# A change to a kernel

A Trainium2 kernel in raw Bass. Each change is traced through the code before it is run; then its result is given, and at the end why.

## The inputs

From the reference program:

~~~python
kernel_name = 'mk_seq_postln_d1_jaxref_r4_3487b8'
~~~

The reference program's inputs, by name, type and shape:

~~~text
L0_attn_x: float32 [8, 512, 256]
L0_attn_c_attn_w: float32 [768, 256]
L0_attn_c_attn_b: float32 [768]
L0_attn_q2l_w: float32 [32, 16]
L0_attn_q2l_b: float32 [32]
L0_attn_kv2l_w: float32 [32, 16]
L0_attn_kv2l_b: float32 [32]
L0_attn_l2o_w: float32 [16, 32]
L0_attn_l2o_b: float32 [16]
L0_attn_wqk_w: float32 [32, 32]
L0_attn_wqk_b: float32 [32]
L0_attn_cproj_w: float32 [256, 256]
L0_attn_cproj_b: float32 [256]
L0_ffn_norm_g: float32 [256]
L0_ffn_norm_b: float32 [256]
L0_ffn_slot_g: float32 [256]
L0_ffn_slot_b: float32 [256]
L0_ffn_scale: float32 [1]
L0_ffn_slot_embeds: float32 [16, 64, 256]
L0_ffn_Wg: float32 [16, 256, 512]
L0_ffn_bg: float32 [16, 512]
L0_ffn_Wu: float32 [16, 256, 512]
L0_ffn_bu: float32 [16, 512]
L0_ffn_Wd: float32 [16, 512, 256]
L0_ffn_bd: float32 [16, 256]
~~~

## The kernel

This version passes the check below. Parts that the changes do not touch are left out, as marked.

~~~python
import concourse.bass as bass
from concourse import mybir
B, T, C = 8, 512, 256
H, HD, L = 16, 16, 32
E, S, F, DO = 16, 64, 512, 256
P = 128
GH = P // L
G = H // GH
NT = T // P
NC = C // P
NS = E * S // P
NF = F // P
NP = E // 2
TERMS = 3
KS_ROWS = TERMS * L
EPS = 1e-5
SCALE = float(L) ** -0.5
MASKED = -1e30
RSQRT_MAGIC = 1597463007.0
NEWTON = 3
RING = 3
QUAD = 4
GROUP_SLOTS = 8
SPAN = G * GROUP_SLOTS
MAX_UNITS = ((0, 0, 4), (1, 0, 4), (2, 0, 2), (2, 2, 2), (3, 0, 2), (3, 2, 2))
EXP_UNITS = ((0, 0, 2), (0, 2, 2), (1, 0, 2), (1, 2, 2), (2, 0, 4), (3, 0, 4))
EXP_LAST = (1, 3, 4, 5)
STACK = tuple((n, h) for n in range(TERMS) for h in range(GH))
STACK_SHARES = (STACK[0::2], STACK[1::2])
SHARED_STACKS = 1
ROPE_TURNED = (("sin", 0, 0),)
EARLY_FILLERS = 8
FILLERS = {("lat", 0, 0): 4}
PV_WITH = (1, 1, 3, 3)
UNIT_SLOTS = GROUP_SLOTS / len(MAX_UNITS)
PE_AT = {"lat": -20.25, "wqk": -9.25, "max": 0.0, "neg": 11.0, "exp": 13.25, "v": 14.55, "pv": 15.75, "yT": 28.75, "yTT": 53.5, "cproj": 58.5, "wv": -10.384, "seT": 5.624}
ACT_AT = {"stack": -9.0, "xth": -30.5, "lat": -22.0, "khi": -12.85, "qhi": -9.6, "neg": 9.57, "exp": 11.74, "y": 22.25, "yTT": 52.85, "apply": 76.25, "wlat": -30.402, "senorm": -2.024, "seT": 7, "seh": 9.429}
DVE_AT = {"xtl": -32.0, "blat": -28.9, "kvrows": -28.8, "slotg": -28.781, "shuffle": -21.3, "cos": -17.25, "qlo": -10.0, "max": -3.11, "negmax": 6.05, "v": 11.5, "yT": 26.15, "cproj": 55.1, "ln": 56.75, "wlat": -30.314, "wv": -17.071, "sestat": -23.24, "sescale": -7.5, "sel": 9.985}
POOL_AT = {"sin": -26.06, "add": -23.69, "klo": -21.92, "mask": 2.69, "bias": 42.5}
SP_AT = {"xt": -52.5, "x": 28.5, "stack": -22.15, "store": 83.25}
PE_EARLY = {("lat", 0, 1): -11.099, ("lat", 0, 2): -6.473, ("lat", 0, 3): 2.93, ("wqk", 0, 0): -9.817, ("wqk", 0, 1): -5.784, ("wqk", 0, 2): 5.42, ("v", 0): 14.309}
ACT_EARLY = {("lat", 0, 1): -17.39, ("lat", 0, 2): -6.025, ("lat", 0, 3): 2.059, ("khi", 0, 0): -14.377, ("khi", 0, 1): -5.841, ("khi", 0, 2): 5.453, ("qhi", 0, 0): -13.3, ("qhi", 0, 1): -4.402, ("qhi", 0, 2): 4.692, ("xth", 1): 1.5, ("stack", 0, 0): -6.105}
DVE_EARLY = {("shuffle", 0, 0): -18.709, ("shuffle", 0, 1): -12.839, ("shuffle", 0, 2): -6.098, ("cos", 0, 0): -18.483, ("cos", 0, 1): -8.794, ("cos", 0, 2): 0.11, ("qlo", 0, 0): -11.852, ("qlo", 0, 1): -3.193, ("qlo", 0, 2): 3.507, ("xtl", 1): 0.126, ("v", 0): 11.369}
POOL_EARLY = {("sin", 0, 0): -27.356, ("sin", 0, 1): -14.142, ("sin", 0, 2): -12.276, ("add", 0, 0): -20.727, ("add", 0, 1): -14.137, ("add", 0, 2): -5.746, ("klo", 0, 0): -20.699, ("klo", 0, 1): -12.957, ("klo", 0, 2): -2.743}
SP_EARLY = {("stack", 0, 0): -23.836, ("stack", 0, 1): -10.032, ("stack", 0, 2): -1.655}
def order(at, front=(), last=(), join=(), early={}):
    todo = []
    def add(slot, step):
        todo.append((early.get(step, slot + at[step[0]]), len(todo), step))
# ... lines 50 to 97 left out
PE_FRONT = (
# ... lines 99 to 101 left out
ACT_FRONT = (
# ... lines 103 to 105 left out
DVE_FRONT = (
# ... lines 107 to 109 left out
POOL_FRONT = (
    ("lo", 0, 0), ("lo", 0, 1), ("sum", 0, 0), ("lo", 0, 2), ("zl", 1), ("lo", 0, 3), ("sum", 0, 1),
)
SP_FRONT = (("c2", 0, 0), ("c2", 0, 1), ("slots", -1, 1), ("z", 2), ("slots", 0, 0), ("c2", 0, 2), ("c2", 0, 3))
PE_LAST = (
    ("topT", 0), ("c2", 0, 0), ("sumT", -1, 1), ("topB", 0), ("sumB", -1, 1), ("slots", -1, 1), ("c2", 0, 1), ("slots", 0, 0),
    ("sumT", 0, 0), ("slots", 0, 1), ("sumB", 0, 0), ("c2", 0, 2), ("sumT", 0, 1), ("c2", 0, 3), ("sumB", 0, 1),
)
ACT_LAST = (
    ("c2", 0, 0), ("e", 0, 0), ("e", 0, 1), ("sumB", -1, 1), ("e", 0, 2), ("c2", 0, 1), ("e", 0, 3), ("weight", 0, 1),
    ("weight", 0, 2), ("weight", 0, 3), ("early", 0), ("sumB", 0, 0), ("c2", 0, 2), ("late", 0), ("c2", 0, 3), ("sumB", 0, 1),
)
DVE_LAST = (
    ("topT", 0), ("sumT", -1, 1), ("sub", 0, 0), ("sub", 0, 1), ("sub", 0, 2), ("sub", 0, 3), ("slots", -1, 1), ("weight", 0, 1),
    ("sumT", 0, 0), ("weight", 0, 2), ("early", 0), ("slots", 0, 0), ("late", 0), ("sumT", 0, 1), ("slots", 0, 1),
)
POOL_LAST = (
    ("lo", 0, 0), ("lo", 0, 1), ("sum", 0, 0), ("lo", 0, 2), ("lo", 0, 3), ("sum", 0, 1),
)
SP_LAST = (("weight", 0, 1), ("weight", 0, 2), ("weight", 0, 3), ("early", 0), ("slots", -1, 1), ("slots", 0, 0), ("weight", 1, 0),
           ("c2", 0, 0), ("c2", 0, 1), ("c2", 0, 2), ("c2", 0, 3), ("slots", 0, 1))
PE_JOIN = (20, 8, 4, 3, 1)
ACT_JOIN = (11, 7, 4, 2, 1, 1, 1, 1, 1, 1, 1, 1, 1, 1, 1, 1, 1, 1, 1, 1, 1, 1, 1, 1, 1, 1, 1, 1, 1, 1, 1, 1, 1, 1, 1, 1, 1)
DVE_JOIN = (5, 4, 4, 3, 2, 2)
SP_JOIN = (5, 4, 2, 2, 2, 2, 2, 2, 2, 2, 2, 1, 1, 1)
POOL_JOIN = ()
LAST_SLOTS = {("slots", B - 1, 0): 0, ("sumT", B - 1, 0): 1, ("slots", B - 1, 1): 2, ("sumB", B - 1, 0): 1, ("c2", B - 1, 2): 3, ("sumT", B - 1, 1): 1,
              ("c2", B - 1, 3): 3, ("sumB", B - 1, 1): 1}
PAIR_STEPS = ("lat", "max", "exp", "v", "yTT", "cproj", "wv", "seT", "zT", "s1", "topT", "topB", "sumT", "sumB", "c2", "slots")
MISC_STEPS = ("wqk", "neg", "yT")
def block_kernel(nc, a, out):
    f32, f32r, bf16, i32 = mybir.dt.float32, mybir.dt.float32r, mybir.dt.bfloat16, mybir.dt.int32
    ALU, ACT, AX = mybir.AluOpType, mybir.ActivationFunctionType, mybir.AxisListType
    pe_steps = order(PE_AT, PE_FRONT, PE_LAST, PE_JOIN, PE_EARLY)
    slot_of, turn_of, FILLS = fills(pe_steps)
    misc_no = {s: n for n, s in enumerate(s for s in pe_steps if s[0] in MISC_STEPS)}
    x1_dram = nc.dram_tensor("x1_dram", (B, P, NT * C), f32).ap()
    z_dram = nc.dram_tensor("z_dram", (B, P, NT * C), f32).ap()
    c2_dram = nc.dram_tensor("c2_dram", (B, P, NS * T), f32).ap()
    sl_dram = nc.dram_tensor("sl_dram", (E, P, NC, B, S), f32).ap()
    KB = 1024
    at = [(nc.sbuf_base + 63) // 64 * 64]
    def place(name, shape, dt, offset=None):
        size = 2 if dt == bf16 else 4
        for n in shape[1:]:
            size *= n
        size = (size + 31) // 32 * 32
        base = at[0] if offset is None else offset
        if offset is None:
            at[0] += size
        assert base + size <= nc.sbuf_usable_end, (name, base + size)
        return nc.alloc_sbuf_tensor_at(name, shape, dt, offset=base)
# ... lines 162 to 248 left out
    def rows_of(i):
        s1s.append(place(f"s1s{i}", [P, NT, E * S], f32))
        c1.append(place(f"c1{i}", [P, NT, E * S], f32))
    def dispatch_of(i):
        dh.append(place(f"dh{i}", [P, NT, 512], f32r))
        dl.append(place(f"dl{i}", [P, NT, 512], f32r))
# ... lines 255 to 262 left out
    sls = [place(f"sls{i}", [P, NC, 512], f32) for i in range(2)]
# ... lines 264 to 266 left out
    wg, wu, wd, sl = ([place(f"{n}0", shape, f32)] for n, shape in
                      (("wg", [P, NC, F]), ("wu", [P, NC, F]), ("wd", [P, NF, DO]), ("sl", [P, NC, B * S])))
# ... lines 269 to 278 left out
    wdh, wdl = ([place(f"{n}0", [P, NF, DO], f32r)] for n in ("wdh", "wdl"))
# ... lines 280 to 307 left out
    ring = [nc.alloc_psum_tensor(f"ring{r}", [P, 2, 512], f32) for r in range(RING)]
    tail = nc.alloc_psum_tensor("tail", [P, 2, 512], f32)
    misc, ybank = tail[:, 0, :], tail[:, 1, :]
    pairs = ring + [tail]
    sem = nc.alloc_semaphore
# ... lines 313 to 318 left out
    pair_drained = [sem(f"pair_drained{r}") for r in range(QUAD)]
# ... lines 320 to 323 left out
    cosed, shuffled, sined, roped = sem("cosed"), sem("shuffled"), sem("sined"), sem("roped")
    q_high, k_high, k_low = sem("q_high"), sem("k_high"), sem("k_low")
    stacked = [sem(f"stacked{g}") for g in range(G)]
    max_placed = [sem(f"max_placed{g}") for g in range(G)]
    neg_ready = sem("neg_ready")
    masked = sem("masked")
    ln_ready, applied = sem("ln_ready"), sem("applied")
    x1_stored, z_stored = sem("x1_stored"), sem("z_stored")
    dve_chain = sem("dve_chain")
    z_loaded = [sem(f"z_loaded{i}") for i in range(2)]
    z_high, z_low, xn_high, xn_low = sem("z_high"), sem("z_low"), sem("xn_high"), sem("xn_low")
    s1_max, rows_ready = sem("s1_max"), sem("rows_ready")
    topped, shifted, e_made, d_low, summed = (sem(n) for n in ("topped", "shifted", "e_made", "d_low", "summed"))
    c2_stored, sl_stored = [sem(f"c2_stored{k}") for k in range(4)], [sem(f"sl_stored{h}") for h in range(2)]
    waited = sem("waited")
    w_loaded = [[sem(f"w_loaded{i}_{k}") for k in range(4)] for i in range(2)]
    bias_loaded = [sem(f"bias_loaded{i}") for i in range(2)]
    w_high, w_low, w_low_pool = sem("w_high"), sem("w_low"), sem("w_low_pool")
    early_high, wd_low = sem("early_high"), sem("wd_low")
    gated, hid_high, hid_low = sem("gated"), sem("hid_high"), sem("hid_low")
    down_filled, down_drained = sem("down_filled"), sem("down_drained")
    eo_placed = [sem(f"eo_placed{i}") for i in range(2)]
    c2_loaded = [[sem(f"c2_loaded{i}_{k}") for k in range(NS // 2)] for i in range(2)]
    x1_loaded = [sem(f"x1_loaded{i}") for i in range(2)]
    c2_used = sem("c2_used")
    acc_filled, acc_drained = [sem(f"acc_filled{i}") for i in range(2)], [sem(f"acc_drained{i}") for i in range(2)]
    scale_ready, out_ready = sem("scale_ready"), sem("out_ready")
    out_stored = [sem(f"out_stored{i}") for i in range(2)]
    def slot(step):
        return slot_of[step]
    def fill_count(step, done=1):
        return turn_of[step] + done
    def misc_count(step, done=1):
        return misc_no[step] + done
    def last_read(engine, g):
        read = ("exp", B - 1, g, len(EXP_UNITS) - 1)
        engine.wait_ge(pair_filled[slot(read)], fill_count(read))
    def stack_rows(engine, g, n, h):
        rows = slice(h * L, (h + 1) * L)
        parts = (slice(1, 3), slice(0, 4, 2), slice(1, 4, 2))[n]
        engine.dma_start(fp(qks[n * L:(n + 1) * L, g, :, h, :]), fp(stg[g % 2][rows, parts, :])).then_inc(stacked[g], 16)
    def group(b, g, done=1):
        return b * G + g + done
    def bcast(ap, shape):
        return ap.to_broadcast(shape)
    def heads_of(tile, heads, n):
        if heads == 2:
            return tile[:, :, 0:n]
        return tile[:, :, :].rearrange("p k s -> p (k s)")[:, 0:heads * n].rearrange("p (h n) -> p h n", n=n)
    FIRST_SPLITS = (1, 2, 3, 0)
    READY = (B - 1) * S
    GBD_DVE, LOW_DVE, BLAT_DVE, ROWS_DVE, STAT_DVE, WV_DVE = 1, 5, 9, 11, 15, 16
    SE_DVE = WV_DVE + 2 + 3 * NEWTON + 1
    MASK_READY, POOL_SETUP = 8, 10
    IN_LAT, IN_SMALL, IN_ROPE, IN_SG, IN_SE, IN_TAIL = 5, 7, 2, 3, 1, 4
    ATTN_CHAIN, COMBINE_CHAIN = G + G + 3 + 1 + 3 * NEWTON, 13
    CHAIN = B * ATTN_CHAIN + B * 2
    cos2, sin2 = (bcast(t[:, :].unsqueeze(1), [P, 2, T]) for t in (cos, sin))
    GU_FIRST = (slot(("slots", B - 1, 1)) + 1) % RING
    GU_FILLS = [len(range((r - GU_FIRST) % RING, 2 * NF, RING)) for r in range(RING)]
    gu_filled = [sem(f"gu_filled{r}") for r in range(RING)]
    gu_drained = [sem(f"gu_drained{r}") for r in range(RING)]
    def gu_slot(i, f):
        return (i * NF + f + GU_FIRST) % RING
    def gu_count(p, i, f, done=1):
        r = gu_slot(i, f)
        return p * GU_FILLS[r] + (i * NF + f) // RING + done
    acc = ((ring[gu_slot(1, 1)], tail), (ring[gu_slot(1, 2)], ring[gu_slot(1, 3)]))
    last_down = ring[gu_slot(1, 2)]
    EARLY = 3
    HALVES = (range(0, NT // 2), range(NT // 2, NT))
    def mm3(dst, lh, ll, rh, rl, first, last):
        nc.tensor.matmul(dst, lh, rh, start=first, stop=False)
        nc.tensor.matmul(dst, ll, rh, start=False, stop=False)
        return nc.tensor.matmul(dst, lh, rl, start=False, stop=last)
    def fp(ap):
        return ap.bitcast(f32)
    def first(p):
        return isinstance(p, int) and p == 0
    def apart(engine):
        engine.sem_inc(waited, 1)
    def repeat(engine, round_, n):
        round_(0)
        with engine.Fori(1, n) as i:
            round_(i)
    with nc.Block() as block:
        @block.sync
        def _(sp):
            def x_t(b):
                sp.dma_start(xt[b % 2][:, :, :], a["x_t"][b, :, :].rearrange("(c p) t -> p c t", p=P)).then_inc(xt_loaded[b % 2], 16)
# ... lines 414 to 422 left out
            sp.dma_start(l2b[:, :], a["l2o_bias"]).then_inc(in_small, 16)
            sp.dma_start(se[:, :, :], a["slots"].rearrange("(n p) d -> p n d", p=P)).then_inc(in_se, 16)
            x_t(1)
            sp.dma_start(cw[:, :, :], a["cproj_t"].rearrange("(c p) n -> p c n", p=P)).then_inc(in_tail, 16)
# ... lines 427 to 429 left out
            def load_z(b):
                sp.wait_ge(z_stored, (b + 1) * 16)
                sp.dma_start(z[b % 2][:, :, :], z_dram[b, :, :]).then_inc(z_loaded[b % 2], 16)
            def load_weight(p, i, k):
                e = 2 * p + i
                dst, src = (
                    (sl[i], sl_dram[e, :, :, :, :].rearrange("p c b s -> p c (b s)")),
                    (wg[i], a["wg"][e, :, :].rearrange("(c p) f -> p c f", p=P)),
                    (wu[i], a["wu"][e, :, :].rearrange("(c p) f -> p c f", p=P)),
                    (wd[i], a["wd"][e, :, :].rearrange("(c p) f -> p c f", p=P)),
                )[k]
                sp.dma_start(dst[:, :, :], src).then_inc(w_loaded[i][k], 16)
            def load_bias(p, i):
                e = 2 * p + i
                sp.dma_start(bias_e[i][:, :], a["bias_e"][e, :, :]).then_inc(bias_loaded[i], 16)
                sp.dma_start(bdb[i][:, :], bcast(a["bd"][e, :, :], [P, DO])).then_inc(bias_loaded[i], 16)
            for st in order(SP_AT, SP_FRONT, SP_LAST, SP_JOIN, SP_EARLY):
# ... lines 447 to 456 left out
                elif name == "stack":
# ... lines 458 to 460 left out
                    if b:
                        done = ("exp", b - 1, g, len(EXP_UNITS) - 1)
                        sp.wait_ge(pair_filled[slot(done)], fill_count(done))
                    for n, h in STACK_SHARES[0] if group(b, g, 0) < SHARED_STACKS else STACK:
                        stack_rows(sp, g, n, h)
# ... lines 466 to 472 left out
                            sp.wait_ge(pair_filled[slot(read)], fill_count(read))
                        load_z(b)
                    else:
                        sp.wait_ge(pair_filled[slot(("zT", b - 2))], fill_count(("zT", b - 2)))
                        sp.wait_ge(z_low, b - 1)
                        load_z(b)
                    if b == B - 1:
                        sp.wait_ge(x1_stored, B * 16)
                        for k in range(1, 4):
                            load_weight(0, 1, k)
                        for i in range(2):
                            load_bias(0, i)
                elif name == "c2":
                    n = st[2]
                    sp.wait_ge(pair_drained[slot(st)], fill_count(st))
                    sp.dma_start(c2_dram[b, :, 2 * n * T:2 * (n + 1) * T], c2s[n][:, :, :]).then_inc(c2_stored[n], 16)
                elif name == "early":
                    sp.wait_ge(sl_stored[0], (B - 1) * NC * 16)
                    sp.dma_start(sl[0][:, :, 0:READY], sl_dram[0, :, :, 0:B - 1, :].rearrange("p c b s -> p c (b s)")).then_inc(w_loaded[0][0], 16)
                elif name == "weight":
                    if st == ("weight", 0, 1):
                        read = ("s1", B - 1, NT - 1)
                        sp.wait_ge(pair_filled[slot(read)], fill_count(read))
                    elif st[2] == 0:
                        sp.wait_ge(sl_stored[0], B * NC * 16)
                    load_weight(0, b, st[2])
                elif name == "slots":
                    h = st[2]
                    sp.wait_ge(pair_drained[slot(st)], fill_count(st))
                    for d in range(NC):
                        dst = sl_dram[h * (E // 2):(h + 1) * (E // 2), :, d, b, :].rearrange("e p s -> p e s")
                        sp.dma_start(dst, sls[h][:, d, :].rearrange("p (e s) -> p e s", s=S)).then_inc(sl_stored[h], 16)
            def reload(p, i):
                n = 2 * p + i
                for count, k in ((1, 0), (2, 1)):
                    sp.wait_ge(w_low, 3 if first(p) and i == 0 else 3 * n + count)
                    apart(sp)
                    load_weight(p + 1, i, k)
                if not (first(p) and i == 0):
                    sp.wait_ge(w_low_pool, n)
                    apart(sp)
                load_weight(p + 1, i, 2)
                sp.wait_ge(w_low, 3 * n + 3)
                if first(p) and i == 0:
                    sp.wait_ge(wd_low, 1)
                apart(sp)
                load_weight(p + 1, i, 3)
            def place_eo(p, i):
                sp.wait_ge(down_drained, 2 * p + i + 1)
                apart(sp)
                for r in range(2):
                    sp.dma_start(eo[i * S:(i + 1) * S, p, r::2, :], est[i][r * S:(r + 1) * S, :, :]).then_inc(eo_placed[i], 16)
            sp.wait_ge(sl_stored[1], B * NC * 16)
            for k in range(4):
                sp.wait_ge(c2_stored[k], B * 16)
            def pair(p):
                reload(p, 0)
                if not first(p):
                    place_eo(p - 1, 1)
                    load_bias(p, 1)
                reload(p, 1)
                place_eo(p, 0)
                load_bias(p + 1, 0)
            repeat(sp, pair, NP - 1)
            def load_c2(q, i, k):
                b = 2 * q + i
                sp.dma_start(c2[i][:, 2 * k:2 * k + 2, :], c2_dram[b, :, 2 * k * T:2 * (k + 1) * T].rearrange("p (n t) -> p n t", n=2)).then_inc(c2_loaded[i][k], 16)
            def load_x1(q, i):
                sp.dma_start(x1b[i][:, :, :], x1_dram[2 * q + i, :, :]).then_inc(x1_loaded[i], 16)
            def store(q, i, tiles=range(NT), part=0):
                b = 2 * q + i
                ts = slice(tiles[0], tiles[-1] + 1)
                sp.wait_ge(out_ready, b + part + 1)
                apart(sp)
                sp.dma_start(out[b, :, :].rearrange("(n p) c -> p n c", p=P)[:, ts, :], y3[i][:, ts, :]).then_inc(out_stored[i], 16)
# ... lines 548 to 580 left out
        def _(pool):
            nc.gpsimd.memset(ident[:, :], 0.0).then_inc(pool_ready, 1)
            nc.gpsimd.memset(identb[:, :], 0.0).then_inc(pool_ready, 1)
            nc.gpsimd.memset(maskb[:, :, :], 0.0).then_inc(pool_ready, 1)
            nc.gpsimd.memset(ones[:, :], 1.0).then_inc(pool_ready, 1)
            nc.gpsimd.memset(zeros[:, :, :], 0.0).then_inc(pool_ready, 1)
            pool.wait_ge(pool_ready, 5)
            for m in (ident, identb):
                nc.gpsimd.affine_select(out=m[:, :], in_=m[:, :], compare_op=ALU.not_equal, fill=1.0, base=0,
                                        pattern=[[-1, P]], channel_multiplier=1).then_inc(pool_ready, 1)
            nc.gpsimd.affine_select(out=maskb[:, :, :], in_=maskb[:, :, :], compare_op=ALU.is_ge, fill=MASKED, base=0,
                                    pattern=[[0, GH], [-1, P]], channel_multiplier=1).then_inc(pool_ready, 1)
            pool.wait_ge(pool_ready, MASK_READY)
            nc.gpsimd.memset(va[:, :, :, HD:L], 1.0).then_inc(pool_ready, 1)
            pool.wait_ge(pool_ready, 9)
            nc.gpsimd.memset(fp(qks[KS_ROWS:KS_ROWS + 2, :, 1, :, :]), 1.0).then_inc(pool_ready, 1)
            pool.wait_ge(pool_ready, POOL_SETUP)
            pool.wait_ge(setup_dve, GBD_DVE)
            g3 = gbd[:, :].rearrange("p (h o) -> p h o", o=HD)
            nc.gpsimd.affine_select(out=g3, in_=g3, compare_op=ALU.is_ge, fill=0.0, base=0,
                                    pattern=[[-HD, P // HD], [0, HD]], channel_multiplier=1).then_inc(gbd_masked, 1)
            pool.wait_ge(gbd_masked, 1)
            nc.gpsimd.affine_select(out=g3, in_=g3, compare_op=ALU.is_ge, fill=0.0, base=HD - 1,
                                    pattern=[[HD, P // HD], [0, HD]], channel_multiplier=-1).then_inc(gbd_masked, 1)
            pool.wait_ge(in_rope, IN_ROPE * 16)
            for st in order(POOL_AT, POOL_FRONT, POOL_LAST, POOL_JOIN, POOL_EARLY):
                name, b = st[:2]
                if name == "sin":
                    g = st[2]
                    if st in ROPE_TURNED:
                        src = ("lat", b, g)
                        pool.wait_ge(pair_drained[slot(src)], fill_count(src))
                        nc.gpsimd.tensor_tensor(out=rope[:, :, :], in0=lat[:, :, :], in1=cos2, op=ALU.mult).then_inc(cosed, 1)
                    else:
                        pool.wait_ge(shuffled, group(b, g))
                        nc.gpsimd.tensor_tensor(out=rot[:, :, :], in0=rot[:, :, :], in1=sin2, op=ALU.mult).then_inc(sined, 1)
                elif name == "add":
                    g = st[2]
                    if ("sin", b, g) not in ROPE_TURNED:
                        pool.wait_ge(sined, group(b, g))
                        pool.wait_ge(cosed, group(b, g))
                        nc.gpsimd.tensor_tensor(out=rope[:, :, :], in0=rope[:, :, :], in1=rot[:, :, :], op=ALU.add).then_inc(roped, 1)
                elif name == "klo":
                    g = st[2]
                    pool.wait_ge(k_high, group(b, g))
                    nc.gpsimd.tensor_tensor(out=stg[g % 2][:, 3, :], in0=rope[:, 1, :], in1=fp(stg[g % 2][:, 2, :]),
                                            op=ALU.subtract).then_inc(k_low, 1)
                elif name == "mask":
                    g, j = st[2:]
                    for u, unit in enumerate(EXP_UNITS):
                        if unit[0] == j:
                            done = ("exp", b, g, u)
                            pool.wait_ge(pair_drained[slot(done)], fill_count(done))
                    m = pt[j][:, :, 0:P]
                    nc.gpsimd.affine_select(out=m, in_=m, compare_op=ALU.is_ge, fill=0.0, base=0,
                                            pattern=[[0, GH], [1, P]], channel_multiplier=-1).then_inc(masked, 1)
                elif name == "bias":
                    if b == 0:
                        pool.wait_ge(in_tail, IN_TAIL * 16)
                    pool.wait_ge(x_loaded[b % 2], (b // 2 + 1) * 16)
                    nc.gpsimd.tensor_tensor(out=x[b % 2][:, :, :], in0=x[b % 2][:, :, :],
                                            in1=bcast(cpb[:, :].unsqueeze(1), [P, NT, C]), op=ALU.add).then_inc(x_biased, 1)
                elif name == "lo":
                    u = st[2]
                    h, rows = u // 2, slice(u % 2 * 2, u % 2 * 2 + 2)
                    pool.wait_ge(e_made, 4 * b + u + 1)
                    if b == 0 and u == 0:
                        last_read(pool, 2)
                    elif b == 0 and u == 2:
                        pool.wait_ge(y_filled, B * G)
                    nc.gpsimd.tensor_tensor(out=dl[h][:, rows, :], in0=e2[u][:, :, :], in1=fp(dh[h][:, rows, :]), op=ALU.subtract).then_inc(d_low, 1)
                elif name == "sum":
                    h = st[2]
                    n = 4 * b + 2 * h + 2
                    pool.wait_ge(e_made, n)
                    nc.gpsimd.tensor_tensor(out=e2[2 * h][:, :, :], in0=e2[2 * h][:, :, :], in1=e2[2 * h + 1][:, :, :], op=ALU.add).then_inc(summed, 1)
                    pool.wait_ge(summed, n - 1)
                    nc.gpsimd.tensor_tensor(out=e2[2 * h][:, 0, :], in0=e2[2 * h][:, 0, :], in1=e2[2 * h][:, 1, :], op=ALU.add).then_inc(summed, 1)
                elif name == "zl":
                    pool.wait_ge(z_high, b + 1)
                    nc.gpsimd.tensor_tensor(out=zl[b % 2][:, :, :], in0=z[b % 2][:, :, :], in1=fp(zh[b % 2][:, :, :]),
                                            op=ALU.subtract).then_inc(z_low, 1)
            def split_low(p, i):
                n = 2 * p + i
                pool.wait_ge(w_high, n * 4 + 3)
                nc.gpsimd.tensor_tensor(out=wul[i][:, :, :], in0=wu[i][:, :, :], in1=fp(wuh[i][:, :, :]), op=ALU.subtract).then_inc(w_low_pool, 1)
            def expert(p, i, more):
                if more:
                    split_low(p + i, 1 - i)
                for f in range(NF):
                    n = (2 * p + i) * NF + f
                    pool.wait_ge(hid_high, n + 1)
                    nc.gpsimd.tensor_tensor(out=hl[:, f, :], in0=hid[f % 2][:, :], in1=fp(hh[:, f, :]), op=ALU.subtract).then_inc(hid_low, 1)
            def pair(p):
                for i in range(2):
                    expert(p, i, True)
                    if first(p) and i == 0:
                        pool.wait_ge(w_high, FIRST_SPLITS.index(3) + 1)
                        nc.gpsimd.tensor_tensor(out=wdl[0][:, :, :], in0=wd[0][:, :, :], in1=fp(wdh[0][:, :, :]), op=ALU.subtract).then_inc(wd_low, 1)
            repeat(pool, pair, NP - 1)
            expert(NP - 1, 0, True)
            expert(NP - 1, 1, False)
        @block.scalar
        def _(act):
            for dst, src, landed in (
                (kvr[:, :], a["kv_rows"], in_lat), (l2r[:, :], a["l2o_rows"], in_lat), (bqk[:, :], a["b_qk"], in_lat),
                (blr[:, :], a["b_lat"], in_small), (kvb[:, :], a["kv2l_b"].rearrange("(l o) -> l o", o=1), in_small), (bvc[:, :], a["b_v"], in_small),
                (sg[:, :], a["slot_g"], in_sg), (sb_[:, :], a["slot_b"], in_sg),
                (ss[:, :], a["scale"].rearrange("(o n) -> o n", o=1).to_broadcast([P, 1]), in_sg),
            ):
                act.dma_start(dst, src).then_inc(landed, 16)
            raw = [[t[i] for t in (sl, wg, wu, wd)] for i in range(2)]
            highs = [[t[i] for t in (slh, wgh, wuh, wdh)] for i in range(2)]
            def split_high(p, i, k):
                act.wait_ge(w_loaded[i][k], (p + 1) * 16)
                if k == 0:
                    for c in range(NC):
                        last = nc.scalar.activation(slh[i][:, c, :], sl[i][:, c, :], ACT.Identity, bias=nb_[:, c:c + 1])
                else:
                    last = nc.scalar.activation(highs[i][k][:, :, :], raw[i][k][:, :, :], ACT.Copy)
                last.then_inc(w_high, 1)
            for st in order(ACT_AT, ACT_FRONT, ACT_LAST, ACT_JOIN, ACT_EARLY):
                name, b = st[:2]
                if st in slot_of:
                    tile = pairs[slot(st)]
                    full, empty = pair_filled[slot(st)], pair_drained[slot(st)]
                if name == "xth":
                    act.wait_ge(xt_loaded[b % 2], (b // 2 + 1) * 16)
                    nc.scalar.activation(xth[b % 2][:, :, :], xt[b % 2][:, :, :], ACT.Copy).then_inc(x_high, 1)
                elif name == "lat":
                    g = st[2]
                    act.wait_ge(full, fill_count(st))
                    act.wait_ge(shuffled, group(b, g, 0))
                    act.wait_ge(cosed, group(b, g, 0))
# ... lines 715 to 736 left out
                elif name == "seh":
                    c = st[2]
                    done = ("seT", b, c)
                    act.wait_ge(pair_drained[slot(done)], fill_count(done))
                    nc.scalar.activation(seh[:, c, :], seT[:, c, :], ACT.Copy).then_inc(se_high, 1)
                elif name == "khi":
# ... lines 743 to 759 left out
                elif name == "neg":
# ... lines 761 to 764 left out
                    if b:
                        done = ("exp", b - 1, g, len(EXP_UNITS) - 1)
                        act.wait_ge(pair_filled[slot(done)], fill_count(done))
                    act.wait_ge(misc_drained, misc_count(st))
                    act.dma_start(fp(qks[KS_ROWS:KS_ROWS + 2, g, 0, :, :]), fp(mts[g % 2][:, :])).then_inc(max_placed[g], 16)
                elif name == "exp":
                    j, h, heads = EXP_UNITS[st[3]]
# ... lines 772 to 794 left out
                elif name == "xn":
                    act.wait_ge(pair_drained[slot(("zT", b))], fill_count(("zT", b)))
                    if b:
                        for t in range(NT):
# ... lines 799 to 807 left out
                elif name == "s1":
# ... lines 809 to 823 left out
                    elif b >= 2 and n == 0:
                        read = ("topB", b - 2)
                        act.wait_ge(pair_drained[slot(read)], fill_count(read))
                    nc.scalar.activation(s1s[b % 2][:, n, :].rearrange("p (k s) -> p k s", k=2), tile[:, :, :], ACT.Copy)
                    nc.scalar.activation(c1[b % 2][:, n, :].rearrange("p (k s) -> p k s", k=2), tile[:, :, :], ACT.Exp,
                                         bias=m1[:, b % 2, n:n + 1], accum_out=cs[:, b % 2, n:n + 1]).then_inc(empty, 1)
                elif name == "e":
# ... lines 831 to 834 left out
                    else:
                        act.wait_ge(pair_drained[slot(("topB", b))], fill_count(("topB", b)))
                    if b:
                        read = ("slots", b - 1, h)
# ... lines 839 to 845 left out
                elif name == "sumB":
                    h = st[2]
                    act.wait_ge(full, fill_count(st))
                    act.wait_ge(sl_stored[h], b * NC * 16)
                    if b == 0:
                        read = ("cproj", B - 1)
                        act.wait_ge(pair_filled[slot(read)], fill_count(read))
                    nc.scalar.activation(sls[h][:, 1, :], tile[:, 0, :], ACT.Copy).then_inc(empty, 1)
                elif name == "c2":
                    n = st[2]
# ... lines 856 to 863 left out
                elif name == "early":
                    act.wait_ge(w_loaded[0][0], 16)
                    for c in range(NC):
                        last = nc.scalar.activation(slh[0][:, c, 0:READY], sl[0][:, c, 0:READY], ACT.Identity, bias=nb_[:, c:c + 1])
                    last.then_inc(early_high, 1)
                elif name == "late":
                    done = ("slots", B - 1, 0)
                    act.wait_ge(pair_drained[slot(done)], fill_count(done))
                    for c in range(NC):
                        last = nc.scalar.activation(slh[0][:, c, READY:], sls[0][:, c, 0:S], ACT.Identity, bias=nb_[:, c:c + 1])
                    last.then_inc(w_high, 1)
                elif name == "weight":
                    if st == ("weight", 0, 1):
                        read = ("topB", B - 2)
                        act.wait_ge(pair_drained[slot(read)], fill_count(read))
                    split_high(0, b, st[2])
            def gelu(p, i, f):
                act.wait_ge(gu_filled[gu_slot(i, f)], gu_count(p, i, f))
                if f == 0:
                    act.wait_ge(bias_loaded[i], (p + 1) * 32)
                nc.scalar.activation(gate[f % 2][:, :], ring[gu_slot(i, f)][:, 0, :], ACT.Gelu, bias=bias_e[i][:, f:f + 1]).then_inc(gated, 1)
            def hid_split(p, i, f):
                if f == 0 and not (first(p) and i == 0):
                    act.wait_ge(down_filled, 2 * p + i)
                act.wait_ge(gu_drained[gu_slot(i, f)], gu_count(p, i, f))
                nc.scalar.activation(hh[:, f, :], hid[f % 2][:, :], ACT.Copy).then_inc(hid_high, 1)
            def expert(p, i, more):
                gelu(p, i, 0)
                if more:
                    split_high(p + i, 1 - i, 0)
                gelu(p, i, 1)
                if more:
                    split_high(p + i, 1 - i, 1)
                    split_high(p + i, 1 - i, 2)
                hid_split(p, i, 0)
                gelu(p, i, 2)
                hid_split(p, i, 1)
                if more:
                    if first(p) and i == 0:
                        for k in range(2):
                            act.wait_ge(c2_stored[k], B * 16)
                    split_high(p + i, 1 - i, 3)
                gelu(p, i, 3)
                hid_split(p, i, 2)
                hid_split(p, i, 3)
            def pair(p):
                for i in range(2):
                    expert(p, i, True)
# ... lines 912 to 914 left out
            def scale(q, i, tiles=range(NT), part=0):
                b = 2 * q + i
                act.wait_ge(scale_ready, b + part + 1)
                for k in tiles:
                    last = nc.scalar.activation(y3[i][:, k, :], y3[i][:, k, :], ACT.Identity, bias=nmr3[i][:, k:k + 1], scale=r3_[i][:, k:k + 1])
                last.then_inc(out_ready, 1)
            def combine_two(q):
                scale(q, 0)
                scale(q, 1)
# ... lines 924 to 928 left out
        def _(dve):
            count = [0]
            def link(ins):
                count[0] += 1
                ins.then_inc(setup_dve, 1)
                dve.wait_ge(setup_dve, count[0])
            def rsqrt(link, var, v, y, t):
                link(nc.vector.tensor_scalar(out=v, in0=var, scalar1=EPS, scalar2=None, op0=ALU.add))
                rsqrt_of(link, v, y, t)
            def rsqrt_of(link, v, y, t):
                link(nc.vector.tensor_scalar(out=y.bitcast(i32), in0=v.bitcast(i32), scalar1=-0.5, scalar2=RSQRT_MAGIC, op0=ALU.mult, op1=ALU.add))
                for _ in range(NEWTON):
                    link(nc.vector.scalar_tensor_tensor(out=t, in0=y, scalar=-0.5, in1=y, op0=ALU.mult, op1=ALU.mult))
                    link(nc.vector.tensor_tensor(out=t, in0=t, in1=v, op=ALU.mult))
                    link(nc.vector.scalar_tensor_tensor(out=y, in0=t, scalar=1.5, in1=y, op0=ALU.add, op1=ALU.mult))
# ... lines 944 to 947 left out
            def blink(ins):
                chain[0] += 1
                ins.then_inc(dve_chain, 1)
                dve.wait_ge(dve_chain, chain[0])
# ... lines 952 to 954 left out
            def split_low(p, i, k):
                dve.wait_ge(w_high, (2 * p + i) * 4 + (FIRST_SPLITS.index(k) if first(p) and i == 0 else k) + 1)
                if k == 0:
                    for c in range(NC):
                        last = nc.vector.scalar_tensor_tensor(out=sll[i][:, c, :], in0=sl[i][:, c, :], scalar=nb_[:, c:c + 1],
                                                              in1=fp(slh[i][:, c, :]), op0=ALU.add, op1=ALU.subtract)
                else:
                    last = nc.vector.tensor_tensor(out=lows[i][k][:, :, :], in0=raw[i][k][:, :, :], in1=fp(highs[i][k][:, :, :]), op=ALU.subtract)
                last.then_inc(w_low, 1)
            for st in order(DVE_AT, DVE_FRONT, DVE_LAST, DVE_JOIN, DVE_EARLY):
# ... lines 965 to 968 left out
                if name == "xtl":
                    dve.wait_ge(x_high, b + 1)
                    nc.vector.tensor_tensor(out=xtl[b % 2][:, :, :], in0=xt[b % 2][:, :, :], in1=fp(xth[b % 2][:, :, :]), op=ALU.subtract).then_inc(x_low, 1)
                elif name == "v":
                    dve.wait_ge(full, fill_count(st))
# ... lines 974 to 1005 left out
                elif name == "wv":
# ... lines 1007 to 1009 left out
                    nc.vector.tensor_copy(bv[:, :], tile[:, 0, C:2 * C])
                    nc.vector.tensor_tensor(out=wvl[:, :, :], in0=tile[:, :, 0:C], in1=fp(wvh[:, :, :]), op=ALU.subtract).then_inc(empty, 1)
                elif name == "sestat":
                    dve.wait_ge(in_se, IN_SE * 16)
# ... lines 1014 to 1183 left out
            def hidden(p, i, f):
                n = (2 * p + i) * NF
                dve.wait_ge(gated, n + f + 1)
                dve.wait_ge(hid_low, n + max(f - 1, 0))
                nc.vector.scalar_tensor_tensor(out=hid[f % 2][:, :], in0=ring[gu_slot(i, f)][:, 1, :], scalar=bias_e[i][:, NF + f:NF + f + 1],
                                               in1=gate[f % 2][:, :], op0=ALU.add, op1=ALU.mult).then_inc(gu_drained[gu_slot(i, f)], 1)
            def drain_down(p, i, tile=tail):
                dve.wait_ge(down_filled, 2 * p + i + 1)
                dve.wait_ge(eo_placed[i], p * 32)
                for m in range(2):
                    last = nc.vector.tensor_tensor(out=est[i][:, 2 * m:2 * m + 2, :], in0=tile[:, m, :].rearrange("p (q o) -> p q o", q=2),
                                                   in1=bcast(bdb[i][:, :].unsqueeze(1), [P, 2, DO]), op=ALU.add)
                last.then_inc(down_drained, 1)
            def expert(p, i, more):
                hidden(p, i, 0)
                if more:
                    split_low(p + i, 1 - i, 0)
                hidden(p, i, 1)
                if more:
                    split_low(p + i, 1 - i, 1)
                if i == 1:
                    drain_down(p, 0)
                elif not first(p):
                    drain_down(p - 1, 1)
                hidden(p, i, 2)
                if more:
                    split_low(p + i, 1 - i, 3)
                hidden(p, i, 3)
            def pair(p):
                for i in range(2):
                    expert(p, i, True)
# ... lines 1215 to 1222 left out
                def clink(ins):
                    chain[0] += 1
                    ins.then_inc(dve_chain, 1)
                    dve.wait_ge(dve_chain, CHAIN + (b + part) * COMBINE_CHAIN + chain[0])
                    apart(dve)
# ... lines 1228 to 1247 left out
            def combine_two(q):
                norm_out(q, 0)
                norm_out(q, 1)
# ... lines 1251 to 1256 left out
            def fill(bank, n):
                for _ in range(n):
                    nc.tensor.matmul(bank, identb[:, :], maskb[:, :, :], start=True, stop=True)
# ... lines 1260 to 1487 left out
            def pair(p):
                for i in range(2):
                    gate_up(p, i, 0)
                    gate_up(p, i, 1)
                    if i == 1:
                        down_step(p, 0)
                    elif not first(p):
                        down_step(p - 1, 1)
                    gate_up(p, i, 2)
                    gate_up(p, i, 3)
# ... lines 1498 to 1524 left out
            def combine_two(q):
                for i in range(2):
                    pe.wait_ge(acc_drained[i], q)
                    apart(pe)
                    combine(q, i)
# ... lines 1530 to 1537 left out
def kernel(**inputs):
# ... lines 1539 to 1541 left out
    def blocks(v):
        return np.ascontiguousarray(v.reshape(-1, P).T)
# ... lines 1544 to 1553 left out
    arrays = {
        "x": n["x"], "x_t": n["x"].transpose(0, 2, 1), "c_attn_w": n["c_attn_w"],
        "b_qk": blocks(n["c_attn_b"][0:2 * C]), "b_v": blocks(n["c_attn_b"][2 * C:3 * C]),
        "cos_t": np.tile(np.cos(angle), (GH, 1)), "sin_t": np.tile(np.sin(angle) * sign, (GH, 1)),
        "wl": wl, "wq": wq, "b_lat": np.stack([np.tile(n["q2l_b"], GH), np.tile(n["kv2l_b"], GH)], axis=1), "b_wq": np.tile(n["wqk_b"], GH)[:, None],
        "kv_rows": np.tile(n["kv2l_w"], (1, P // HD)), "kv2l_b": n["kv2l_b"],
        "l2o_rows": np.tile(n["l2o_w"].T, (1, P // HD)), "l2o_bias": np.tile(n["l2o_b"], P // HD)[None, :],
# ... lines 1561 to 1567 left out
    aps = {k: nc.dram_tensor(f"in_{k}", v.shape, mybir.dt.from_np(v.dtype), kind="ExternalInput").ap() for k, v in arrays.items()}
    out = nc.dram_tensor("out", (B, T, C), mybir.dt.float32, kind="ExternalOutput").ap()
# ... lines 1570 to 1573 left out
~~~

## The check

Each version is built for the chip and then run in the instruction-level simulator with its race detector on. The run must end, and the outputs must be finite and agree with the reference within bounds. A version can fail by a data race, a semaphore race, a deadlock, NaN or inf, wrong values, a read of memory that it has not written, or a refusal by the build. The simulator fills memory that was never written with NaN and refuses most reads of bytes that still belong to an earlier tile. The race detector takes semaphore waits and drains, with what follows from them, as order. Queue order serves between TensorE's matmuls and transposes, except in the row-tile case below; on another engine it does not order a compute instruction's write after an earlier compute instruction's read, whatever the distance. It also counts as data races, when nothing orders them, two engines on one PSUM bank and 32-partition quadrant, reads included; two matmuls from different row tiles of one tiling mode into one bank and quadrant; and two Pool instructions in which different Q7 cores both read or both write the same 16 partitions, the cores being counted from each operand's start partition. A wait on an engine's compute instruction covers its earlier compute instructions. Most reads of SBUF or PSUM bytes last written under another tensor's name are refused, padding included.

## Change 1, to the kernel above

~~~diff
--- before.py
+++ after.py
@@ -126,7 +126,7 @@
 POOL_LAST = (
     ("lo", 0, 0), ("lo", 0, 1), ("sum", 0, 0), ("lo", 0, 2), ("lo", 0, 3), ("sum", 0, 1),
 )
-SP_LAST = (("weight", 0, 1), ("weight", 0, 2), ("weight", 0, 3), ("early", 0), ("slots", -1, 1), ("slots", 0, 0), ("weight", 1, 0),
+SP_LAST = (("weight", 0, 1), ("weight", 0, 2), ("weight", 0, 3), ("early", 0, 0), ("slots", -1, 1), ("early", 0, 1), ("late", 0), ("slots", 0, 0),
            ("c2", 0, 0), ("c2", 0, 1), ("c2", 0, 2), ("c2", 0, 3), ("slots", 0, 1))
 PE_JOIN = (20, 8, 4, 3, 1)
 ACT_JOIN = (11, 7, 4, 2, 1, 1, 1, 1, 1, 1, 1, 1, 1, 1, 1, 1, 1, 1, 1, 1, 1, 1, 1, 1, 1, 1, 1, 1, 1, 1, 1, 1, 1, 1, 1, 1, 1)
@@ -339,7 +339,7 @@
     w_loaded = [[sem(f"w_loaded{i}_{k}") for k in range(4)] for i in range(2)]
     bias_loaded = [sem(f"bias_loaded{i}") for i in range(2)]
     w_high, w_low, w_low_pool = sem("w_high"), sem("w_low"), sem("w_low_pool")
-    early_high, wd_low = sem("early_high"), sem("wd_low")
+    early_high, early_loaded, wd_low = sem("early_high"), sem("early_loaded"), sem("wd_low")
     gated, hid_high, hid_low = sem("gated"), sem("hid_high"), sem("hid_low")
     down_filled, down_drained = sem("down_filled"), sem("down_drained")
     eo_placed = [sem(f"eo_placed{i}") for i in range(2)]
@@ -488,13 +488,18 @@
                     sp.dma_start(c2_dram[b, :, 2 * n * T:2 * (n + 1) * T], c2s[n][:, :, :]).then_inc(c2_stored[n], 16)
                 elif name == "early":
                     sp.wait_ge(sl_stored[0], (B - 1) * NC * 16)
-                    sp.dma_start(sl[0][:, :, 0:READY], sl_dram[0, :, :, 0:B - 1, :].rearrange("p c b s -> p c (b s)")).then_inc(w_loaded[0][0], 16)
+                    e = st[2]
+                    if e == 1:
+                        sp.wait_ge(summed, 4 * b + 1)
+                    sp.dma_start(sl[e][:, :, 0:READY], sl_dram[e, :, :, 0:B - 1, :].rearrange("p c b s -> p c (b s)")).then_inc((w_loaded[0][0], early_loaded)[e], 16)
+                elif name == "late":
+                    done = ("slots", B - 1, 0)
+                    sp.wait_ge(pair_drained[slot(done)], fill_count(done))
+                    sp.dma_start(sl[1][:, :, READY:], sls[0][:, :, S:2 * S]).then_inc(w_loaded[1][0], 16)
                 elif name == "weight":
                     if st == ("weight", 0, 1):
                         read = ("s1", B - 1, NT - 1)
                         sp.wait_ge(pair_filled[slot(read)], fill_count(read))
-                    elif st[2] == 0:
-                        sp.wait_ge(sl_stored[0], B * NC * 16)
                     load_weight(0, b, st[2])
                 elif name == "slots":
                     h = st[2]
@@ -671,12 +676,11 @@
                     n = (2 * p + i) * NF + f
                     pool.wait_ge(hid_high, n + 1)
                     nc.gpsimd.tensor_tensor(out=hl[:, f, :], in0=hid[f % 2][:, :], in1=fp(hh[:, f, :]), op=ALU.subtract).then_inc(hid_low, 1)
+            pool.wait_ge(w_high, FIRST_SPLITS.index(3) + 1)
+            nc.gpsimd.tensor_tensor(out=wdl[0][:, :, :], in0=wd[0][:, :, :], in1=fp(wdh[0][:, :, :]), op=ALU.subtract).then_inc(wd_low, 1)
             def pair(p):
                 for i in range(2):
                     expert(p, i, True)
-                    if first(p) and i == 0:
-                        pool.wait_ge(w_high, FIRST_SPLITS.index(3) + 1)
-                        nc.gpsimd.tensor_tensor(out=wdl[0][:, :, :], in0=wd[0][:, :, :], in1=fp(wdh[0][:, :, :]), op=ALU.subtract).then_inc(wd_low, 1)
             repeat(pool, pair, NP - 1)
             expert(NP - 1, 0, True)
             expert(NP - 1, 1, False)
@@ -693,6 +697,8 @@
             highs = [[t[i] for t in (slh, wgh, wuh, wdh)] for i in range(2)]
             def split_high(p, i, k):
                 act.wait_ge(w_loaded[i][k], (p + 1) * 16)
+                if first(p) and i == 1 and k == 0:
+                    act.wait_ge(early_loaded, 16)
                 if k == 0:
                     for c in range(NC):
                         last = nc.scalar.activation(slh[i][:, c, :], sl[i][:, c, :], ACT.Identity, bias=nb_[:, c:c + 1])
~~~

### Trace

1. Hunks, in order.
   - `SP_LAST`: `("early", 0)` becomes `("early", 0, 0)`. `("early", 0, 1)` and `("late", 0)` are added before `("slots", 0, 0)`, and `("weight", 1, 0)` goes.
   - A new semaphore `early_loaded`.
   - SP branches: "early" loads `sl[e]` columns 0:448 from `sl_dram[e]`. "late" loads `sl[1]` columns 448:512 from `sls[0]`. "weight" loses `sp.wait_ge(sl_stored[0], B * NC * 16)`.
   - Pool: the `wdl[0]` subtraction moves from after `expert(0, 0, True)` to before `pair`.
   - ACT: `split_high` gains a wait on `early_loaded` for p = 0, i = 1, k = 0.

2. Step expansion. The body of `order` is left out, so the batch shift of a LAST entry is not visible. `("slots", 0, 0)` must become batch 7, since `LAST_SLOTS` names `("slots", B - 1, 0)`, while `weight` keeps its literal i. With "early" shifted to b = 7, `4 * b + 1` is 29. Whether "early" is shifted stays unseen.

3. Shapes. READY = 7 * 64 = 448. `sl[1][:, :, 0:448]` matches `sl_dram[1, :, :, 0:7, :]` as [128, 2, 448]. "late" has [128, 2, 64] on both sides, and `sls[0]` columns 64:128 are expert 1, because the store splits 512 columns as `"p (e s) -> p e s"`. Both are SBUF or DRAM fp32 copies from SP, which are legal. The two writes are disjoint and together cover all 512 columns.

4. Are the sources of the early load landed? Each "slots" step issues NC = 2 DMAs of 16 on `sl_stored[h]`, so one batch adds 32. `wait_ge(sl_stored[0], 224)` covers batches 0 to 6, if the count cannot be filled by batch 7. Batch 7's stores sit later in SP order, so 224 needs all of the earlier ones. Expert 1 lies in h = 0 (experts 0 to 7). This closes.

5. Is `sls[0]` ready for "late"? It waits `pair_drained` for `("slots", 7, 0)`, the same wait as the SP "slots" store and ACT's "late", which reads both c rows of that buffer. It closes at `sp.wait_ge(pair_drained[slot(done)], fill_count(done))`.

6. What does `sl[1]` overlay? Its placement is left out. It holds 2 * 512 * 4 = 4096 bytes. The wait on `summed` at 4b + 1 follows the first add of h = 0, `e2[0] + e2[1]`, with `lo` for u = 0 and 1 earlier on Pool. That wait suits a reuse of `e2[1]`. With b = 7 both Pool reads are covered, and ACT's writes precede them through `e_made`. No printed line contradicts this.

7. Could SP block itself at `summed` 29? Pool's `sum(7, 0)` needs `e_made` 30, hence batch 7's z. SP already passes `("weight", 0, 1)` first, which waits for `("s1", 7, 3)` to be filled, so every z load it needs has been issued. `slots(6, 1)` is also issued before. No cycle appears in the printed waits.

8. Is the split of expert 1 counted right? "late" brings `w_loaded[1][0]` to 16 and "early" brings `early_loaded` to 16. `split_high(0, 1, 0)` waits both, each with a single DMA behind it. Later rounds put `(p + 2) * 16` on `w_loaded[1][0]` from `load_weight(p + 1, 1, 0)`, so the counts hold. `first(p)` is true only for the Python 0. DVE's `split_low(0, 1, 0)` follows through `w_high`.

9. The moved `wdl[0]` write waits `w_high` at `FIRST_SPLITS.index(3) + 1` = 3, which is after splits 1, 2 and 3, so `wdh[0]` and `wd[0]` are ready. ACT's "weight" steps do not depend on Pool's expert loop. `wdl[0]` comes from `place` with no offset given, but the allocator cursor around it is left out, so an overlay with bytes still in use cannot be ruled out from print. `reload` still waits `wd_low` 1 before overwriting `wd[0]`.

10. Now the removed wait. The old `("weight", 1, 0)` did two things: it guarded its own load, and it was the SP's wait for `sl_stored[0]` to reach 8 * 2 * 16 = 256. Who reads `sl_dram` after the loop? `reload(0, 0)` calls `load_weight(1, 0, 0)`, so e = 2, with source `sl_dram[2, :, :, :, :]`: all eight batches. Batch 7 of expert 2 is written by `("slots", 0, 0)`, the h = 0 store counted on `sl_stored[0]`.

11. Which waits stand between them now? After the loop there are `sp.wait_ge(sl_stored[1], B * NC * 16)` and the four `c2_stored[k]` waits. The first covers h = 1 (experts 8 to 15) and the others cover `c2_dram`. `reload` adds `w_low` 3, from DVE splits of weights already in SBUF. The printed ACT wait on `sl_stored[h]` in "sumB" is `b * NC * 16`, at most 224. SP "early" also stops at 224. Before the change, 256 was awaited on SP itself, which ordered every later `sl_dram` read for experts 2 to 7.

12. Does another path imply the store landed? Expert 0's batch 7 comes from `sls[0]` in ACT "late", and expert 1's now comes from `sls[0]` in SP "late". Neither depends on the DRAM store any more. Before, `w_loaded[1][0]` reaching ACT also carried it. Does the later h = 1 store on the same SP queue, or the c2 stores, cover it? The Trainium skill (DMA page) states that two DMAs through one queue are not ordered in their writes and that completion is not FIFO per issuing engine; a reader must wait for the first DMA's own full semaphore. So `sl_stored[1]` at 256 does not show `sl_stored[0]` at 256.

13. Could an omitted line carry a wait for 256 on `sl_stored[0]`? Parts of the DVE steps, of PE and of SP's tail are left out. The natural place, the pair of waits just after SP's loop, is printed and names only `sl_stored[1]` and `c2_stored`. `down_step` and `gate_up` are left out and are not guessed at. On the printed lines, the batch 7 write of `sl_dram[2..7]` and the read by `load_weight(1, 0, 0)` are unordered. In time the store probably lands long before, so values may come out right, but a race detector needs order.

14. Weighing. The new SBUF loads, counts and shapes hold as printed, given b = 7 for "early". The overlay of `wdl[0]` and the shift in `order` remain possible but unproved. The fault met first is the lost `sl_stored[0]` wait: a DRAM write by SP's last h = 0 stores against the read for expert 2 in `reload(0, 0)`, with no semaphore between them. The forecast is a data race report on `sl_dram`.

Verdict before the run: it fails with a data race (chance of passing: 17 in 100).

### Result

The version passed the check. It also gave the right result on a Trainium2 chip.

## Why change 1 passed

A near version failed with a data race:

~~~text
RaceCondition: Single-core race (core 0)
WRITE(sl1_182) without proper synchronization with prior op WRITE(e21_145) which is Activation instruction #709, but this WRITE is only synchronized with Activation instructions through #704. The current op is SDMA packets on HWDGE queue of SP (qSPDynamicHW) engines 0,1,2,3,4,5,6,7,8,9,10,11,12,13,14,15 (#496 on engine 0).
Prior Instruction I-3685 : ACT Activation out=[dt.float32@e21_145_set:[[1024, 128], [1, 1024]]] in=[dt.float32@e21_145_set:[[1024, 128], [1, 1024]], 0, 1, 0] func=ActivationFunctionType.Exp  update:S[e_made]++1
[cut]
~~~

From that version to this one:

~~~diff
--- before.py
+++ after.py
@@ -127,5 +127,5 @@
     ("lo", 0, 0), ("lo", 0, 1), ("sum", 0, 0), ("lo", 0, 2), ("lo", 0, 3), ("sum", 0, 1),
 )
-SP_LAST = (("weight", 0, 1), ("weight", 0, 2), ("weight", 0, 3), ("early", 0), ("slots", -1, 1), ("late", 0), ("slots", 0, 0),
+SP_LAST = (("weight", 0, 1), ("weight", 0, 2), ("weight", 0, 3), ("early", 0, 0), ("slots", -1, 1), ("early", 0, 1), ("late", 0), ("slots", 0, 0),
            ("c2", 0, 0), ("c2", 0, 1), ("c2", 0, 2), ("c2", 0, 3), ("slots", 0, 1))
 PE_JOIN = (20, 8, 4, 3, 1)
@@ -489,6 +489,8 @@
                 elif name == "early":
                     sp.wait_ge(sl_stored[0], (B - 1) * NC * 16)
-                    for e, landed in ((0, w_loaded[0][0]), (1, early_loaded)):
-                        sp.dma_start(sl[e][:, :, 0:READY], sl_dram[e, :, :, 0:B - 1, :].rearrange("p c b s -> p c (b s)")).then_inc(landed, 16)
+                    e = st[2]
+                    if e == 1:
+                        sp.wait_ge(summed, 4 * b + 1)
+                    sp.dma_start(sl[e][:, :, 0:READY], sl_dram[e, :, :, 0:B - 1, :].rearrange("p c b s -> p c (b s)")).then_inc((w_loaded[0][0], early_loaded)[e], 16)
                 elif name == "late":
                     done = ("slots", B - 1, 0)
~~~

The new load of `sl[1]` is the easiest place to break. The message shows that `sl1` shares bytes with `e21`: it sets a DMA write of `sl1_182` against ACT's in-place `Exp` on `e21_145`, known to SP only through Activation #704 while the `Exp` is #709. In the near version both early loads followed `sl_stored[0]` at 7 * 2 * 16 = 224, which says nothing of batch 7's `e` steps.

Here `("early", 0, 1)` is a separate step after `("slots", -1, 1)` with `sp.wait_ge(summed, 4 * b + 1)`. For b = 7 that is 29: batches 0 to 6 give 4 each, 28, and the next increment is Pool's add of `e2[0]` and `e2[1]`. Pool waits `e_made` 30 before it, and the `lo` reads precede it. So the Exp and the printed Pool reads are done, and `late` follows the wait on SP.

The dropped wait for 256 on `sl_stored[0]` is covered by the unchanged `sp.wait_ge(sl_stored[1], B * NC * 16)`. Batch 7's h = 1 stores follow its h = 0 stores on SP, and both have 128 as slowest dimension, so k = 16. By the Trainium skill (DMA page), each engine's semaphore increment lands only after that engine's earlier writes.

The trace in hindsight. Step 12 went wrong: "So `sl_stored[1]` at 256 does not show `sl_stored[0]` at 256." It used the DMA page's warning about data descriptors and left out the same page's rule on the increment, a strongly ordered write. The page's counterexample is a later k = 1 DMA after an earlier k = 16 one; the trace never computed k. The printed `sl_dram[...].rearrange("e p s -> p e s")` and `sls[h][:, d, :]` have 128 partitions slowest for both values of h, so all 16 engines take part in both stores. `SP_LAST` places `("slots", 0, 0)` before `("slots", 0, 1)`, and the post-loop wait needs the last of the latter.

Step 10 found the right read, but step 11 called only experts 8 to 15 covered; steps 13 and 14 carried the false race on. Step 6 was right about the wait at 29. Step 9's open question on `wdl[0]` met no race in this run, and its offset is not printed.

To carry over. When a wait on an earlier DMA's semaphore is removed, check whether a remaining wait is on a later DMA of the same queue that uses every SDMA engine of the earlier one: its full count then covers the earlier writes. When a load is moved earlier into overlaid bytes, find the wait that covers the last user of those bytes.
